# A change to a kernel

A Trainium2 kernel in raw Bass. Each change is traced through the code before it is run; then its result is given, and at the end why.

## The inputs

From the reference program:

~~~python
kernel_name = 'mk_metaformer_d4_conv_nchw256_r4_b543c5'
~~~

The reference program's inputs, by name, type and shape:

~~~text
x: float32 [8, 64, 32, 32]
L0_conv_bn_gamma: float32 [64]
L0_conv_bn_beta: float32 [64]
L0_conv_wk: float32 [64, 64]
L0_conv_bk: float32 [64]
L0_conv_wq: float32 [64, 64]
L0_conv_bq: float32 [64]
L0_conv_wv: float32 [64, 64]
L0_conv_bv: float32 [64]
L0_conv_w_fc1: float32 [2, 2]
L0_conv_b_fc1: float32 [2]
L0_conv_w_fc2: float32 [2, 2]
L0_conv_b_fc2: float32 [2]
L0_conv_w_se: float32 [2]
L0_conv_b_se: float32 []
L0_conv_w_rep: float32 [64, 64]
L0_conv_b_rep: float32 [64]
L0_ffn_gate_w: float32 [64, 16]
L0_ffn_gate_b: float32 [16]
L0_ffn_w1: float32 [16, 64, 128]
L0_ffn_w2: float32 [16, 64, 128]
L0_ffn_w3: float32 [16, 128, 64]
L1_conv_w1: float32 [16, 64]
L1_conv_w2: float32 [64, 16]
L1_conv_w_exp: float32 [8, 16]
L1_conv_weight: float32 [8, 64, 64, 3, 3]
L1_ffn_Wg: float32 [64, 8]
L1_ffn_bg: float32 [8]
L1_ffn_W1: float32 [8, 64, 256]
L1_ffn_b1: float32 [8, 256]
L1_ffn_W2: float32 [8, 256, 64]
L1_ffn_b2: float32 [8, 64]
L2_conv_conv_w: float32 [16, 64]
L2_conv_conv_b: float32 [16]
L2_conv_conv_k_w: float32 []
L2_conv_conv_k_b: float32 []
L2_conv_conv_k2_w: float32 []
L2_conv_conv_k2_b: float32 []
L2_conv_conv_kernel_w: float32 [25]
L2_conv_conv_kernel_b: float32 [25]
L2_conv_conv_kernel2_w: float32 [9]
L2_conv_conv_kernel2_b: float32 [9]
L2_conv_fuse_w: float32 [32, 16]
L2_conv_fuse_b: float32 [32]
L2_conv_adap_b: float32 [16]
L2_conv_atrous_b: float32 [16]
L2_ffn_Wg: float32 [64, 8]
L2_ffn_bg: float32 [8]
L2_ffn_W1: float32 [8, 64, 256]
L2_ffn_b1: float32 [8, 256]
L2_ffn_W2: float32 [8, 256, 64]
L2_ffn_b2: float32 [8, 64]
L3_conv_offset_w: float32 [18, 64, 3, 3]
L3_conv_offset_b: float32 [18]
L3_conv_deform_w: float32 [64, 64, 3, 3]
L3_conv_gn_gamma: float32 [64]
L3_conv_gn_beta: float32 [64]
L3_ffn_gate_w: float32 [64, 16]
L3_ffn_gate_b: float32 [16]
L3_ffn_w1: float32 [16, 64, 128]
L3_ffn_w2: float32 [16, 64, 128]
L3_ffn_w3: float32 [16, 128, 64]
~~~

## The kernel

This version passes the check below. Parts that the changes do not touch are left out, as marked.

~~~python
from contextlib import ExitStack
import numpy as np
import concourse.bass as bass
from concourse import mybir
ALU = mybir.AluOpType
ACT = mybir.ActivationFunctionType
F32 = mybir.dt.float32
F32R = mybir.dt.float32r
AX = mybir.AxisListType
P = 128
B, C, H, W = 8, 64, 32, 32
HALVES = 2
IMAGES = B // HALVES
PIX = H * W
N = IMAGES * PIX
TILES = N // P
BANK = 512
HEADS = 2
HK = C // HEADS
CM = 16
class Mixture:
    def __init__(self, experts, hidden):
        self.experts, self.hidden = experts, hidden
SWIGLU = Mixture(experts=16, hidden=128)
GELU = Mixture(experts=8, hidden=256)
CHUNK = BANK
CHUNKS = N // CHUNK
CHUNK_TILES = CHUNK // P
LOWEST = -3.0e38
LN_TILES = 4
def spread(ap, axis, count):
    shape = list(ap.shape)
    shape.insert(axis, count)
    return ap.unsqueeze(axis).broadcast_to(shape)
def layer_norm(k, turn, eps, loads, router=None, stats=None):
    nc, x, xn = k.nc, k.x, k.xn
    WIDE = LN_TILES * P
    STEPS = N // WIDE
    ROWS = LN_TILES * HALVES
    t = turn * STEPS
    s, g = k.ln, k.gt
    with ExitStack() as ctx:
        def sb(name, shape):
            return ctx.enter_context(nc.sbuf_tensor(f"ln{turn}_{name}", shape, F32))
        def ps(name, shape):
            return ctx.enter_context(nc.psum_tensor(f"ln{turn}_{name}", shape, F32))
# ... lines 47 to 52 left out
        if router:
            top_two, w, tokens = router
# ... lines 55 to 57 left out
        def _(sp):
            if turn == 0:
                for j in range(1, IMAGES):
                    load_image(k, sp, j)
            for to, source, semaphore in loads:
                sp.dma_start(to, source).then_inc(semaphore, 16)
        def cols(i):
            return slice(i * WIDE, (i + 1) * WIDE)
# ... lines 66 to 71 left out
        def _(pe):
            def means(i):
                if i >= 2:
                    pe.wait_ge(s.squared, t + i - 1)
                if turn == 0:
# ... lines 77 to 89 left out
            def scales(i):
# ... lines 91 to 93 left out
                for q in range(LN_TILES):
                    last = pe.matmul(wide[:, i % 2, q * P:(q + 1) * P], k.rows[:, q * P:(q + 1) * P],
# ... lines 96 to 104 left out
            if turn == 0:
                pe.wait_ge(k.constants, k.constants_all)
            staggered(means, variances, scales, *([route] if router else []))
            if turn == 0:
                pe.wait_ge(k.more_constants, 16 * 2)
        @block.scalar
        def _(act):
# ... lines 112 to 123 left out
            def highs(i):
                act.wait_ge(s.normed, t + i + 1)
                act.copy(tokens[0][:, cols(i)], xn[:, cols(i)]).then_inc(g.high, 1)
            staggered(squares, deviations, *([highs] if router else []))
        if router:
            @block.gpsimd
            def _(pool):
                size = w.first.shape[1]
                pieces = [slice(i * size // STEPS, (i + 1) * size // STEPS) for i in range(STEPS)]
                pool.wait_ge(w.loaded, w.all)
                for i in range(STEPS):
                    pool.tensor_copy(w.high[:, pieces[i]], w.first[:, pieces[i]]).then_inc(g.w_high, 1)
                for i in range(STEPS):
                    pool.wait_ge(g.w_high, k.mixtures * STEPS + i + 1)
                    pool.tensor_tensor(w.low[:, pieces[i]], w.first[:, pieces[i]],
                                       w.high[:, pieces[i]].bitcast(F32), ALU.subtract)
                    pool.wait_ge(g.high, k.mixtures * STEPS + i + 1)
                    pool.tensor_tensor(tokens[1][:, cols(i)], xn[:, cols(i)],
                                       tokens[0][:, cols(i)].bitcast(F32), ALU.subtract)
        @block.vector
        def _(dve):
# ... lines 145 to 149 left out
            def norm(i):
                dve.wait_ge(s.centred, t + i + 1)
                dve.wait_ge(s.wide, t + i + 1)
                dve.tensor_tensor(xn[:, cols(i)], xn[:, cols(i)], wide[:, i % 2, :],
                                  ALU.mult).then_inc(s.normed, 1)
# ... lines 155 to 170 left out
class TopTwo:
    STEPS = 17
    def __init__(self, k, ctx, m):
        def sb(name, shape):
            return ctx.enter_context(k.nc.sbuf_tensor(f"gt{k.mixtures}_{name}", shape, F32))
# ... lines 176 to 186 left out
    def pick(self, dve, i):
        k, E, T = self.k, self.experts, self.tiles
# ... lines 189 to 192 left out
        self.done(dve, dve.tensor_tensor(rank[:], equal[:], spread(k.countdown[:, 0:E], 1, T), ALU.mult))
        self.done(dve, dve.tensor_reduce(place[:], rank[:], AX.X, ALU.max))
        self.done(dve, dve.tensor_tensor(hot[:], rank[:], spread(place[:], 2, E), ALU.is_equal))
        if i == 0:
            self.done(dve, dve.scalar_tensor_tensor(out=logits[:], in0=hot[:], scalar=LOWEST, in1=logits[:],
                                                    op0=ALU.mult, op1=ALU.add))
        else:
            dve.tensor_tensor(self.small[:, 0, :], best[:], self.best[0][:], ALU.subtract).then_inc(k.gt.gap, 1)
    def exponential(self, act):
        act.wait_ge(self.k.gt.gap, self.k.mixtures + 1)
        act.activation(self.small[:, 1, :], self.small[:, 0, :], ACT.Exp).then_inc(self.k.gt.exp, 1)
    def gates(self, dve):
        k, E, T, small = self.k, self.experts, self.tiles, self.small
        dve.wait_ge(k.gt.exp, k.mixtures + 1)
        self.done(dve, dve.tensor_scalar(small[:, 2, :], small[:, 1, :], 1.0, None, ALU.add))
        self.done(dve, dve.reciprocal(small[:, 3, :], small[:, 2, :]))
        self.done(dve, dve.tensor_tensor(small[:, 2, :], small[:, 1, :], small[:, 3, :], ALU.mult))
        self.done(dve, dve.tensor_tensor(self.equal[:], self.one_hot[0][:], spread(small[:, 3, :], 2, E), ALU.mult))
        self.done(dve, dve.tensor_tensor(self.rank[:], self.one_hot[1][:], spread(small[:, 2, :], 2, E), ALU.mult))
        self.done(dve, dve.tensor_tensor(k.gate[:, 0:T * E].rearrange("p (t e) -> p t e", e=E), self.equal[:],
                                         self.rank[:], ALU.add))
        assert self.step == (k.mixtures + 1) * self.STEPS
def half(h):
    return slice(h * C, (h + 1) * C)
def chunk(i):
    return slice(i * CHUNK, (i + 1) * CHUNK)
class Gates:
    SLOTS = 4
    def __init__(self, k, ctx, E, name):
        self.k, self.E, self.s = k, E, k.mx
        self.spread = ctx.enter_context(k.nc.sbuf_tensor(name + "gates", [P, self.SLOTS, CHUNK], F32))
        self.own = k.gate[:, 0:HALVES * TILES * E].rearrange("p (t w) -> p t w", w=HALVES * E)
        self.rows = k.xn[0:HALVES * E, :]
        self.board = k.board[0:HALVES * E, :]
    def turn(self, pe, i, turned):
        for q in range(CHUNK_TILES):
            last = pe.transpose(turned[0:HALVES * self.E, q * P:(q + 1) * P],
                                self.own[:, i * CHUNK_TILES + q, :], self.k.identity[:])
        last.then_inc(self.s.turned.semaphore, 1)
    def keep(self, act, i, turned):
        self.s.turned.wait(act, i + 1)
        act.copy(self.rows[:, chunk(i)], turned[0:HALVES * self.E, :]).then_inc(self.s.rows.semaphore, 1)
    def post(self, sp, i):
        self.s.rows.wait(sp, i + 1)
        sp.dma_start(self.board[:, chunk(i)], self.rows[:, chunk(i)]).then_inc(self.s.posted.semaphore, 16)
    def spread_out(self, sp, n):
        i, e = n // self.E, n % self.E
        if e == 0:
            self.s.posted.wait(sp, 16 * (i + 1))
        if n >= self.SLOTS:
            self.s.gated.wait(sp, n - self.SLOTS + 1)
        for h in range(HALVES):
            row = h * self.E + e
            sp.dma_start(self.spread[half(h), n % self.SLOTS, :],
                         self.board[row, chunk(i)].partition_broadcast(C)).then_inc(
                             self.s.gate[n % self.SLOTS].semaphore, 16)
    def wait(self, dve, n):
        self.s.gate[n % self.SLOTS].wait(dve, 16 * HALVES * (n // self.SLOTS + 1))
    def serve(self, sp, last_layer):
        k, s, E = self.k, self.s, self.E
        self.post(sp, 0)
        for n in range(CHUNKS * E):
            i, e = n // E, n % E
            self.spread_out(sp, n)
            if e == E // 2 and i + 1 < CHUNKS:
                self.post(sp, i + 1)
            if last_layer and e == E // 2 and i >= 1:
                self.store(sp, i - 1)
        if last_layer:
            self.store(sp, CHUNKS - 1)
            sp.wait_ge(k.stored, 16 * HALVES * CHUNKS)
    def store(self, sp, i):
        k = self.k
        self.s.added.wait(sp, self.E * (i + 1))
        j, at = i * CHUNK // PIX, i * CHUNK % PIX
        for h in range(HALVES):
            sp.dma_start(k.out[h * IMAGES + j, :, at:at + CHUNK], k.x[half(h), chunk(i)]).then_inc(k.stored, 16)
    def count(self):
        s, steps = self.s, CHUNKS * self.E
        for gate in s.gate:
            gate.base += 16 * HALVES * (steps // self.SLOTS)
        for signal, count in ((s.turned, CHUNKS), (s.rows, CHUNKS), (s.posted, 16 * CHUNKS), (s.gated, steps),
                              (s.added, steps)):
            signal.base += count
# ... lines 277 to 290 stand in the diff
        return ctx.enter_context(nc.sbuf_tensor(name + n, shape, F32))
# ... lines 292 to 325 stand in the diff
                s.gated.wait(pe, n - 1 if e != TURN_AT + 1 or i + 1 >= CHUNKS else n)
            if e == TURN_AT + 2 and i + 1 < CHUNKS:
                s.rows.wait(pe, i + 2)
            for h in range(HALVES):
# ... lines 330 to 364 stand in the diff
            if n >= GATED:
                s.added.wait(dve, n - GATED + 1)
            dve.tensor_tensor(gated[:, n % GATED, :], out[:, slot(n), :], gates.spread[:, n % gates.SLOTS, :],
                              ALU.mult).then_inc(s.gated.semaphore, 1)
# ... lines 369 to 379 stand in the diff
            s.gated.wait(pool, n + 1)
            if n >= 1:
                s.added.wait(pool, n)
            place = x[:, chunk(n // E)]
            pool.tensor_tensor(place, place, gated[:, n % GATED, :], ALU.add).then_inc(s.added.semaphore, 1)
    @block.sync
# ... lines 386 to 398 stand in the diff
    def sb(n, shape):
        return ctx.enter_context(nc.sbuf_tensor(name + n, shape, F32))
# ... lines 401 to 456 stand in the diff
            e = n % E
            s.third.wait(dve, n + 1)
# ... lines 459 to 465 stand in the diff
            top_two.pick(dve, i)
        top_two.gates(dve)
        for n in range(STEPS):
            gate(n)
    @block.gpsimd
    def _(pool):
        for n in range(STEPS):
            s.gated.wait(pool, n + 1)
            if n >= 1:
                s.added.wait(pool, n)
            place = x[:, chunk(n // E)]
            pool.tensor_tensor(place, place, gated[:, n % GATED, :], ALU.add).then_inc(s.added.semaphore, 1)
    @block.sync
    def _(sp):
        gates.serve(sp, last_layer)
    gates.count()
    for signal, count in ((s.first, STEPS * F), (s.act, STEPS * F), (s.third, STEPS)):
        signal.base += count
def conv0(k, layer, turn):
    nc, x, xn, s = k.nc, k.x, k.xn, k.c0
    QUADS = HALVES * HEADS
    GROUP = 4
    GROUPS = TILES // GROUP
    with ExitStack() as ctx:
        def sb(name, shape):
            return ctx.enter_context(nc.sbuf_tensor("c0_" + name, shape, F32))
        wk, wqv, cols = sb("wk", [P, P]), sb("wqv", [P, 2 * P]), sb("cols", [P, 5])
        bqv, wrep, fc = sb("bqv", [P, 2 * P]), sb("wrep", [HK, HEADS * C]), sb("fc", [1, 14])
        halves, quads, heads = sb("halves", [P, P]), sb("quads", [P, QUADS]), sb("heads", [P, P])
        gamma, beta, bk, b_rep, b_se = (cols[:, i:i + 1] for i in range(5))
        loads = layer_loads(k, [(wk, "c0_wk"), (wqv, "c0_wqv"), (cols, "c0_cols"), (wrep, "c0_wrep"), (fc, "c0_fc"),
                  (halves, "halves"), (quads, "quads"), (heads, "heads")], [(bqv, "c0_bqv")])
        assert LN_TILES * P == BANK
        stats = sb("stats", [P, N // BANK, 6])
        layer_norm(k, turn, 1e-6, loads, stats=stats)
        batch_norm(k, stats, halves, gamma, beta)
        key = sb("key", [P, N])
        qv = sb("qv", [P, TILES, 2 * P])
        key_t = sb("key_t", [P, TILES, P])
        query = sb("query", [P, N])
        key_max, key_sum = sb("key_max", [P, IMAGES]), sb("key_sum", [P, IMAGES])
        key_scale = sb("key_scale", [P, IMAGES])
        q_max, q_sum = sb("q_max", [P, TILES, QUADS]), sb("q_sum", [P, TILES, QUADS])
        context, rows = sb("context", [P, IMAGES, HK]), sb("rows", [P, IMAGES])
        tiny = sb("tiny", [1, 8, 2 * HALVES * IMAGES * HEADS])
        gate_row = sb("gate_row", [1, IMAGES * P])
        context_t = sb("context_t", [HK, IMAGES, P])
        matrix = sb("matrix", [P, IMAGES, P])
        ps = ctx.enter_context(nc.psum_tensor("c0_ps", [P, 8, BANK], F32))
        key_ps = ps[:, 0:2, :]
        block = ctx.enter_context(nc.Block())
        def q_quarter(r):
            return qv[:, r * 8:(r + 1) * 8, 0:P].rearrange("p t (g c) -> p t g c", c=HK)
        @block.tensor
        def _(pe):
            for c in range(N // BANK):
                if c >= 2:
                    pe.wait_ge(s.key, c - 1)
                pe.matmul(ps[:, c % 2, :], wk[:], xn[:, c * BANK:(c + 1) * BANK],
                          start=True, stop=True).then_inc(s.key_ps, 1)
            for g in range(GROUPS):
                if g >= 2:
                    pe.wait_ge(s.qv, g - 1)
                for t in range(GROUP):
                    tile = g * GROUP + t
                    last = pe.matmul(ps[:, 2 + 2 * (g % 2) + t // 2, (t % 2) * 2 * P:(t % 2 + 1) * 2 * P],
                                     xn[:, tile * P:(tile + 1) * P], wqv[:], start=True, stop=True)
                last.then_inc(s.qv_ps, 1)
            for g in range(2 * GROUPS):
                if g < GROUPS:
                    pe.wait_ge(s.key_exp, g // 2 + 1)
                else:
                    pe.wait_ge(s.q_soft, (g - GROUPS) // 2 + 1)
                if g >= 2:
                    pe.wait_ge(s.turned, g - 1)
                for t in range(GROUP):
# ... lines 542 to 545 left out
                if g == GROUPS + 1:
                    pe.wait_ge(s.turned, GROUPS)
# ... lines 548 to 555 left out
            for j in range(IMAGES):
                last = pe.matmul(ps[0:1, 1, j * QUADS:(j + 1) * QUADS], rows[:, j:j + 1], quads[:],
# ... lines 558 to 577 left out
            pe.wait_ge(s.turned, 2 * GROUPS)
# ... lines 579 to 590 left out
        def _(act):
# ... lines 592 to 603 left out
            for g in range(2 * GROUPS):
# ... lines 605 to 607 left out
                act.copy(to, ps[:, 6 + g % 2, :]).then_inc(s.turned, 1)
# ... lines 609 to 611 left out
        def _(dve):
# ... lines 613 to 631 left out
            for r in range(4):
# ... lines 633 to 635 left out
                dve.tensor_tensor(q_quarter(r), q_quarter(r), spread(q_max[:, r * 8:(r + 1) * 8, :], 3, HK),
                                  ALU.mult).then_inc(s.q_soft, 1)
# ... lines 638 to 641 left out
            for g in range(QUADS):
                q = slice(g * HK, (g + 1) * HK)
                last = dve.tensor_tensor(context[q], product[q, :, q], spread(key_scale[q, :], 2, HK), ALU.mult)
            done(last)
            dve.tensor_reduce(rows[:], context[:], AX.X, ALU.add).then_inc(s.small, 1)
# ... lines 647 to 650 left out
            for i, (wo, bo) in enumerate(((0, 4), (6, 10))):
                w4 = fc[:, wo:wo + 4].rearrange("p (m n) -> p m n", n=HEADS)
                prod = tiny[:, 1, 0:32].rearrange("p (t m n) -> p t m n", m=HEADS, n=HEADS)
                done(dve.tensor_tensor(prod, spread(source.rearrange("p (t n) -> p t n", n=HEADS), 2, HEADS),
                                       spread(w4, 1, BT), ALU.mult))
# ... lines 656 to 668 left out
            done(dve.tensor_tensor(tiny[:, 1, 0:16].rearrange("p (t n) -> p t n", n=HEADS),
                                   tiny[:, 7, 0:16].rearrange("p (t n) -> p t n", n=HEADS),
                                   spread(fc[:, 12:14], 1, BT), ALU.mult))
# ... lines 672 to 674 left out
            dve.tensor_tensor(context[:], context[:], spread(ps[:, 1, 32:32 + IMAGES], 2, HK),
                              ALU.mult).then_inc(s.small, 1)
# ... lines 677 to 680 left out
            for h in range(HALVES):
                q = slice(h * C, (h + 1) * C)
# ... lines 683 to 690 left out
    return turn + 1
def batch_norm(k, stats, halves, gamma, beta):
    nc, xn, s = k.nc, k.xn, k.bn
    with ExitStack() as ctx:
        own = ctx.enter_context(nc.sbuf_tensor("bn_own", [P, 4], F32))
        both = ctx.enter_context(nc.sbuf_tensor("bn_both", [P, 8], F32))
        ps = ctx.enter_context(nc.psum_tensor("bn_ps", [P, 2], F32))
        block = ctx.enter_context(nc.Block())
        @block.tensor
        def _(pe):
            pe.wait_ge(s.own, 1)
            pe.wait_ge(k.fetched_sem, k.fetched)
            pe.matmul(ps[:], halves[:], own[:, 0:2], start=True, stop=True).then_inc(s.both, 1)
# ... lines 704 to 709 left out
        def _(dve):
# ... lines 711 to 716 left out
            done(dve.bn_aggr(own[:, 2:4], stats[:]))
            dve.tensor_copy(own[:, 0:1], own[:, 2:3])
            dve.scalar_tensor_tensor(out=own[:, 1:2], in0=own[:, 2:3], scalar=own[:, 2:3], in1=own[:, 3:4],
                                     op0=ALU.mult, op1=ALU.add).then_inc(s.own, 1)
            dve.wait_ge(s.both, 1)
            done(dve.tensor_copy(both[:, 0:2], ps[:]))
            dve.scalar_tensor_tensor(out=both[:, 2:3], in0=both[:, 0:1], scalar=both[:, 0:1], in1=both[:, 1:2],
                                     op0=ALU.mult, op1=ALU.subtract).then_inc(s.neg_var, 1)
            dve.wait_ge(s.dev, 1)
            done(dve.reciprocal(both[:, 4:5], both[:, 3:4]))
            done(dve.tensor_tensor(both[:, 5:6], both[:, 4:5], gamma, ALU.mult))
            done(dve.tensor_tensor(both[:, 6:7], both[:, 0:1], both[:, 5:6], ALU.mult))
            done(dve.tensor_tensor(both[:, 7:8], beta, both[:, 6:7], ALU.subtract))
            dve.tensor_scalar(xn[:], xn[:], both[:, 5:6], both[:, 7:8], ALU.mult, ALU.add)
def conv1(k, layer, turn):
    nc, x, xn, s = k.nc, k.x, k.xn, k.c1
    EXPERTS, RED, POOL, TAPS = 8, 16, 4, 9
# ... lines 734 to 739 left out
    with ExitStack() as ctx:
        def sb(name, shape):
            return ctx.enter_context(nc.sbuf_tensor("c1_" + name, shape, F32))
# ... lines 743 to 746 left out
        layer_norm(k, turn, 1e-6, loads)
# ... lines 748 to 755 left out
        ps = ctx.enter_context(nc.psum_tensor("c1_ps", [P, RING, BANK], F32))
# ... lines 757 to 795 left out
        def _(dve):
# ... lines 797 to 807 left out
            done(dve.tensor_scalar(cell_mean[:].rearrange("p j c -> p (j c)"), tiny[:, 64:128],
                                   1.0 / (CELL * CELL), None, ALU.mult))
            dve.wait_ge(k.fetched_sem, k.fetched)
            done(dve.tensor_tensor(product[:], spread(cell_mean[:], 2, EXPERTS),
                                   spread(wexp[:].rearrange("p (k c) -> p k c", c=CELLS), 1, IMAGES), ALU.mult))
            done(dve.tensor_reduce(expert[:], product[:], AX.X, ALU.add))
            dve.tensor_tensor(expert[:], expert[:], spread(tiny[:, 0:IMAGES], 2, EXPERTS),
                              ALU.mult).then_inc(s.logit, 1)
            dve.wait_ge(s.routing, 1)
            dve.wait_ge(s.cleared, 2)
            for j in range(IMAGES):
                done(dve.tensor_scalar(mixed[:, j], weight[:, 0], routing[:, j, 0:1], None, ALU.mult))
                for e in range(1, EXPERTS - 1):
                    done(dve.scalar_tensor_tensor(out=mixed[:, j], in0=weight[:, e], scalar=routing[:, j, e:e + 1],
                                                  in1=mixed[:, j], op0=ALU.mult, op1=ALU.add))
                e = EXPERTS - 1
                for h in range(HALVES):
                    q = slice(h * C, (h + 1) * C)
                    last = dve.scalar_tensor_tensor(out=kernel[q, j, :, q], in0=by_tap(weight[q, e]),
                                                    scalar=routing[q, j, e:e + 1], in1=by_tap(mixed[q, j]),
                                                    op0=ALU.mult, op1=ALU.add)
# ... lines 829 to 833 left out
    return turn + 1
def conv2(k, layer, turn):
    nc, x, xn, s = k.nc, k.x, k.xn, k.c2
    K, TAPS, A, ATAPS = 5, 25, 3, 9
# ... lines 838 to 840 left out
    with ExitStack() as ctx:
        def sb(name, shape):
            return ctx.enter_context(nc.sbuf_tensor("c2_" + name, shape, F32))
        w, cols = sb("w", [P, Q]), sb("cols", [P, 4])
        row = sb("row", [P, 2 * TAPS + 2 * ATAPS + 4])
# ... lines 846 to 848 left out
        layer_norm(k, turn, 1e-6, loads)
# ... lines 850 to 858 left out
        def _(pe):
# ... lines 860 to 871 left out
            for c in range(2 * IMAGES):
                j, y = c // 2, (c % 2) * HALF
                q = slice(j * Q, (j + 1) * Q)
# ... lines 875 to 913 left out
        def _(dve):
# ... lines 915 to 923 left out
            for o, n, b in ((0, TAPS, 0), (TAPS, ATAPS, 2 * TAPS)):
                scalars = 2 * (TAPS + ATAPS) + (0 if o == 0 else 2)
                done(dve.scalar_tensor_tensor(out=raw[:, o:o + n], in0=row[:, b:b + n], scalar=g[:],
                                              in1=row[:, b + n:b + 2 * n], op0=ALU.mult, op1=ALU.add))
                last = dve.tensor_scalar(taps[:, o:o + n], raw[:, o:o + n], row[:, scalars:scalars + 1],
                                         row[:, scalars + 1:scalars + 2], ALU.mult, ALU.add)
# ... lines 930 to 932 left out
            for t in range(TAPS):
                view = f[:, t // K:t // K + H, t % K:t % K + W]
                if t == 0:
                    ins = dve.tensor_scalar(near[:], view, taps[:, 0:1], adap_b, ALU.mult, ALU.add)
                else:
                    dve.wait_ge(s.near, t)
                    ins = dve.scalar_tensor_tensor(out=near[:], in0=view, scalar=taps[:, t:t + 1], in1=near[:],
                                                   op0=ALU.mult, op1=ALU.add)
# ... lines 941 to 946 left out
    return turn + 1
TAPS = 9
TILE_ROWS = P // W
# ... lines 950 to 952 left out
TAP_GROUP = 3
def conv3(k, layer, turn):
# ... lines 955 to 958 left out
    with ExitStack() as ctx:
        def sb(name, shape, dt=F32):
            return ctx.enter_context(nc.sbuf_tensor("c3_" + name, shape, dt))
# ... lines 962 to 968 left out
        layer_norm(k, turn, 1e-6, loads)
# ... lines 970 to 972 left out
        sums = sb("sums", [P, TILES, HALVES, C])
# ... lines 974 to 982 left out
    return turn + 1
def start_at_one(k, semaphores):
    with ExitStack() as ctx:
        block = ctx.enter_context(k.nc.Block())
        @block.sync
        def _(sp):
            for semaphore in semaphores:
                sp.sem_inc(semaphore, 1)
def offsets(k, PAD, HALF, w_off, off_b, coords, flag):
# ... lines 992 to 995 left out
    with ExitStack() as ctx:
# ... lines 997 to 999 left out
        off = ctx.enter_context(nc.sbuf_tensor("c3_off", [ROWS, N], F32))
        reach = ctx.enter_context(nc.sbuf_tensor("c3_reach", [P, 4], F32))
        most = ctx.enter_context(nc.sbuf_tensor("c3_most", [1, 4], F32))
        ps = ctx.enter_context(nc.psum_tensor("c3_off_ps", [P, 2, BANK], F32))
        turned = ctx.enter_context(nc.psum_tensor("c3_turned", [P, 4, BANK], F32))
# ... lines 1005 to 1027 left out
        def _(pe):
# ... lines 1029 to 1040 left out
            for t in range(TILES):
                pe.wait_ge(s.off, t * P // BANK + 1)
                last = pe.transpose(turned[:, t // PER_BANK, (t % PER_BANK) * ROWS:(t % PER_BANK + 1) * ROWS],
                                    off[:, t * P:(t + 1) * P], k.identity[0:ROWS, 0:ROWS])
                if t % PER_BANK == PER_BANK - 1:
                    last.then_inc(s.turned, 1)
# ... lines 1047 to 1049 left out
        def _(dve):
# ... lines 1051 to 1063 left out
            for c in range(N // BANK):
                dve.wait_ge(s.off_high, c + 1)
                own = off[:, c * BANK:(c + 1) * BANK]
                dve.tensor_tensor(own, own, ps[LOW_ROW:LOW_ROW + ROWS, c % 2, :], ALU.add).then_inc(s.off, 1)
            dve.wait_ge(s.turned, TILES // PER_BANK)
            rows = coords[:].rearrange("p t (n c) -> p t n c", c=2)[:, :, :, 0]
            for b in range(TILES // PER_BANK):
                last = dve.tensor_copy(coords[:, b * PER_BANK:(b + 1) * PER_BANK, :],
                                       turned[:, b, 0:PER_BANK * ROWS].rearrange("p (t r) -> p t r", r=ROWS))
            done(last)
            dve.tensor_reduce(reach[:, 0:1], rows, AX.XY, ALU.max)
            done(dve.tensor_reduce(reach[:, 1:2], rows, AX.XY, ALU.min))
            dve.scalar_tensor_tensor(out=reach[:, 2:3], in0=reach[:, 1:2], scalar=-1.0, in1=reach[:, 0:1],
                                     op0=ALU.mult, op1=ALU.max).then_inc(s.reach, 1)
# ... lines 1078 to 1081 left out
def sample(k, name, s, blocks, w_deform, coords, base, ints, sums, flag):
    nc, xn = k.nc, k.xn
    items = [(ty, h, q0, q1) for ty in range(QTILES) for h in range(HALVES) for q0, q1 in blocks[ty]]
    first = [i == 0 or items[i - 1][:2] != it[:2] for i, it in enumerate(items)]
    last_of = [i + 1 == len(items) or items[i + 1][:2] != it[:2] for i, it in enumerate(items)]
    G = TAPS // TAP_GROUP
    ITEMS, STEPS, SUMS, VALUES = len(items), len(items) * G, HALVES * QTILES, XTILES * G
    VCOLS = TAP_GROUP * C
    RMAX = max(q1 - q0 + 1 for _, _, q0, q1 in items) * TILE_ROWS
    EDGE = REACH + 1
    assert ITEMS % 2 == 0 and STEPS % 2 == 0
    with ExitStack() as ctx:
        def sb(nm, shape, dt=F32):
            return ctx.enter_context(nc.sbuf_tensor(f"c3_{name}_{nm}", shape, dt))
# ... lines 1096 to 1100 left out
        weights = sb("weights", [P, 2, TAP_GROUP, RMAX * W])
        matrix = sb("matrix", [P, 2, TAP_GROUP, RMAX * W])
        turned = ctx.enter_context(nc.psum_tensor(f"c3_{name}_turned", [P, 2, TAP_GROUP, BANK], F32))
# ... lines 1104 to 1116 left out
        def _(pe):
# ... lines 1118 to 1126 left out
            def turn(j, n):
                q0, q1 = items[n // G][2:]
                pe.wait_ge(s.weights, 1 + j * STEPS + n + 1)
                pe.wait_ge(s.matrix, 1 + j * STEPS + max(n - 1, 0))
                for t in range(TAP_GROUP):
                    for q in range(q1 - q0 + 1):
                        last = pe.transpose(turned[:, n % 2, t, q * P:(q + 1) * P],
                                            weights[:, n % 2, t, q * P:(q + 1) * P], k.identity[:])
                last.then_inc(s.turned, 1)
            def multiply(j, n):
                i, g = n // G, n % G
                ty, h, q0, q1 = items[i]
                pe.wait_ge(s.matrix, 1 + j * STEPS + n + 1)
                tile = ty * HALVES + h
                if g == 0 and first[i]:
                    pe.wait_ge(s.summed, 1 + j * SUMS + max(tile - 1, 0))
                for t in range(TAP_GROUP):
                    for q in range(q1 - q0 + 1):
                        last = pe.matmul(sum_ps[:, tile % 2, 0:C], matrix[:, n % 2, t, q * P:(q + 1) * P],
                                         values[:, q0 + q, g, h * VCOLS + t * C:h * VCOLS + (t + 1) * C],
                                         start=(g == 0 and first[i] and t == 0 and q == 0),
                                         stop=(g == G - 1 and last_of[i] and t == TAP_GROUP - 1 and q == q1 - q0))
                last.then_inc(s.used, 1)
            def body(j):
                values_of(j)
                pe.wait_ge(s.values, 1 + (j + 1) * VALUES)
                for n in range(STEPS):
                    turn(j, n)
                    if n > 0:
                        multiply(j, n - 1)
                multiply(j, STEPS - 1)
            run(pe, body)
        @block.scalar
        def _(act):
            def body(j):
# ... lines 1162 to 1166 left out
                for n in range(STEPS):
                    q0, q1 = items[n // G][2:]
                    width = (q1 - q0 + 1) * P
                    act.wait_ge(s.turned, 1 + j * STEPS + n + 1)
                    act.wait_ge(s.used, 1 + j * STEPS + max(n - 1, 0))
                    act.copy(matrix[:, n % 2, :, 0:width], turned[:, n % 2, :, 0:width]).then_inc(s.matrix, 1)
            run(act, body)
        @block.gpsimd
        def _(pool):
            def body(j):
                pool.wait_ge(s.position, 1 + j + 1)
                for i, (ty, h, q0, q1) in enumerate(items):
                    pool.wait_ge(s.hats, 1 + j * ITEMS + max(i - 1, 0))
                    own = position[:, ty, h * 2 * TAPS:(h + 1) * 2 * TAPS].rearrange("p (t c) -> p t c", c=2)
                    rows = (q1 - q0 + 1) * TILE_ROWS
                    start = H + (q0 - ty) * TILE_ROWS - REACH
                    pool.tensor_tensor(dist[:, i % 2, :, 0:W], spread(own[:, :, 1], 2, W),
                                       spread(ints[:, H:H + W], 1, TAPS), ALU.subtract)
                    pool.tensor_tensor(dist[:, i % 2, :, W:W + rows], spread(own[:, :, 0], 2, rows),
                                       spread(ints[:, start:start + rows], 1, TAPS),
# ... lines 1187 to 1189 left out
        def _(dve):
            def body(j):
# ... lines 1192 to 1194 left out
                def negate(i):
                    dve.wait_ge(s.dist, 1 + j * ITEMS + i + 1)
                    dve.wait_ge(s.weights, 1 + j * STEPS + G * max(i - 1, 0))
                    own = dist[:, i % 2, :, 0:used(i)]
                    dve.scalar_tensor_tensor(out=hats[:, i % 2, :, 0:used(i)], in0=own, scalar=-1.0, in1=own,
                                             op0=ALU.mult, op1=ALU.min).then_inc(s.hats, 1)
# ... lines 1201 to 1204 left out
                def weigh(n):
                    i, g = n // G, n % G
                    rows = used(i) - W
                    own = hats[:, i % 2, g * TAP_GROUP:(g + 1) * TAP_GROUP, :]
                    dve.wait_ge(s.hatted, 1 + j * ITEMS + i + 1)
                    dve.wait_ge(s.turned, 1 + j * STEPS + max(n - 1, 0))
                    dve.tensor_tensor(
                        weights[:, n % 2, :, 0:rows * W].rearrange("p t (r c) -> p t r c", c=W),
                        spread(own[:, :, W:W + rows], 3, W), spread(own[:, :, 0:W], 2, rows),
                        ALU.mult).then_inc(s.weights, 1)
                def keep(i):
                    ty, h = items[i][:2]
                    dve.wait_ge(s.used, 1 + j * STEPS + (i + 1) * G)
                    place = sums[:, bass.ds(j * QTILES + ty, 1), h, :].rearrange("p o c -> p (o c)")
                    source = sum_ps[:, (ty * HALVES + h) % 2, 0:C]
                    if flag is None:
                        dve.tensor_scalar(place, source, 1.0, None, ALU.mult).then_inc(s.summed, 1)
                    else:
                        dve.tensor_tensor(place, place, source, ALU.add).then_inc(s.summed, 1)
                dve.wait_ge(s.values_ps, 1 + j * VALUES)
                dve.tensor_scalar(staged[:, EDGE * W:(EDGE + H) * W], xn[:, bass.ds(j * PIX, PIX)], 1.0, None,
                                  ALU.mult).then_inc(s.staged, 1)
# ... lines 1227 to 1231 left out
                for i in range(ITEMS):
# ... lines 1233 to 1238 left out
                    if i > 0 and last_of[i - 1]:
                        keep(i - 1)
                    weigh(G * i + 2)
                keep(ITEMS - 1)
            for edge in (slice(0, EDGE * W), slice((EDGE + H) * W, (EDGE + H + EDGE) * W)):
                dve.memset(staged[:, edge], 0.0)
            run(dve, body)
def group_norm(k, sums, pairs, gamma, beta):
    nc, x, s = k.nc, k.x, k.c3
    STATS = PIX // BANK
    with ExitStack() as ctx:
        def sb(name, shape):
            return ctx.enter_context(nc.sbuf_tensor("gn_" + name, shape, F32))
        y = sb("y", [P, N])
        stats, own = sb("stats", [P, IMAGES * STATS, 6]), sb("own", [P, IMAGES, 4])
        group = sb("group", [P, 7, IMAGES])
        ps = ctx.enter_context(nc.psum_tensor("gn_ps", [P, 2, BANK], F32))
# ... lines 1256 to 1258 left out
        def _(pe):
# ... lines 1260 to 1266 left out
            pe.wait_ge(s.own, 1)
            pe.matmul(mean_ps[:], pairs[:], own[:, :, 0:2], start=True, stop=True).then_inc(s.group, 1)
# ... lines 1269 to 1280 left out
        def _(dve):
# ... lines 1282 to 1290 left out
            for j in range(IMAGES):
                last = dve.bn_aggr(own[:, j, 2:4], stats[:, j * STATS:(j + 1) * STATS, :])
            done(last)
            dve.tensor_copy(own[:, :, 0], own[:, :, 2])
            done(dve.tensor_tensor(own[:, :, 1], own[:, :, 2], own[:, :, 2], ALU.mult))
            dve.tensor_tensor(own[:, :, 1], own[:, :, 1], own[:, :, 3], ALU.add).then_inc(s.own, 1)
            dve.wait_ge(s.group, 1)
            done(dve.tensor_copy(group[:, 0:2], mean_ps[:].rearrange("p j c -> p c j")))
            done(dve.tensor_tensor(group[:, 3], group[:, 0], group[:, 0], ALU.mult))
# ... lines 1300 to 1302 left out
            done(dve.tensor_scalar(group[:, 5], group[:, 4], gamma, None, ALU.mult))
            done(dve.tensor_tensor(group[:, 4], group[:, 0], group[:, 5], ALU.mult))
            dve.tensor_scalar(group[:, 6], group[:, 4], -1.0, beta, ALU.mult, ALU.add).then_inc(s.affine, 1)
# ... lines 1306 to 1313 left out
def load_first(k):
    nc = k.nc
    with ExitStack() as ctx:
        block = ctx.enter_context(nc.Block())
        @block.sync
        def _(sp):
            sp.dma_start(k.centring[:], k.ins["centring"]).then_inc(k.constants, 16)
            load_image(k, sp, 0)
            for to, name in ((k.shifted, "shifted"), (k.rows, "rows")):
# ... lines 1323 to 1331 left out
def layer_loads(k, copies, rows):
    k.fetched += 16 * (len(copies) + len(rows))
    loads = [(to[:], k.ins[name], k.fetched_sem) for to, name in copies]
    loads += [(to[:], k.ins[name].partition_broadcast(P), k.fetched_sem) for to, name in rows]
# ... lines 1336 to 1339 left out
def mixture_loads(k, layer):
# ... lines 1341 to 1343 left out
    E = m.experts
    w.first = w.first_room[:, 0:2 * P * E]
    w.router = w.router_room[:, 0:HALVES * E]
    w.router_bias = w.router_bias_room[:, 0:E]
    copies = [(w.first[0:C], ins[f"f{layer}_first"]), (w.first[C:P], ins[f"f{layer}_first"]),
              (w.second[:], ins[f"f{layer}_second"]), (w.router, ins[f"f{layer}_router"]),
              (w.router_bias, ins[f"f{layer}_router_bias"].partition_broadcast(P))]
    if not swiglu:
        copies += [(w.bias1[:], ins[f"f{layer}_bias1"]),
                   (w.bias2[:], ins[f"f{layer}_bias2"])]
    w.all += 16 * len(copies)
    return [(to, source, w.loaded) for to, source in copies]
def ffn(k, layer, turn, last_layer):
# ... lines 1357 to 1359 left out
    with ExitStack() as ctx:
        def split(name, columns):
            return [ctx.enter_context(k.nc.sbuf_tensor(f"{name}_{part}{layer}", [P, columns], F32R))
                    for part in ("high", "low")]
        tokens = split("tokens", N)
        w.high, w.low = split("first", 2 * P * m.experts)
        top_two = TopTwo(k, ctx, m)
        layer_norm(k, turn, 1e-5, pending_loads(k), router=(top_two, w, tokens))
        (mixture_swiglu if swiglu else mixture_gelu)(k, ctx, w, tokens, top_two, last_layer)
# ... lines 1369 to 1391 left out
class Counted:
    def __init__(self, semaphore):
        self.semaphore, self.base = semaphore, 0
    def wait(self, engine, count):
        engine.wait_ge(self.semaphore, self.base + count)
class MixtureSignals:
    def __init__(self, new):
        self.turned = Counted(new("mx_turned"))
        self.rows = Counted(new("mx_rows"))
        self.posted = Counted(new("mx_posted"))
        self.gate = [Counted(new(f"mx_gate{i}")) for i in range(Gates.SLOTS)]
        self.first = Counted(new("mx_first"))
        self.act = Counted(new("mx_act"))
        self.second = Counted(new("mx_second"))
        self.hidden = Counted(new("mx_hidden"))
        self.third = Counted(new("mx_third"))
        self.gated = Counted(new("mx_gated"))
        self.added = Counted(new("mx_added"))
class BatchNormSignals:
    def __init__(self, new):
        self.stats = new("bn_stats")
        self.own = new("bn_own")
        self.both = new("bn_both")
# ... lines 1415 to 1417 left out
class Conv0Signals:
    def __init__(self, new):
# ... lines 1420 to 1430 left out
        self.turned = new("c0_turned")
# ... lines 1432 to 1466 left out
class Conv3Signals:
    def __init__(self, new):
# ... lines 1469 to 1477 left out
        self.turned = new("c3_turned")
# ... lines 1479 to 1483 left out
        self.own = new("c3_own")
# ... lines 1485 to 1490 left out
class SampleSignals:
    def __init__(self, new, name):
# ... lines 1493 to 1499 left out
        self.weights = new(f"{name}_weights")
        self.turned = new(f"{name}_turned")
# ... lines 1502 to 1504 left out
        self.all = [self.staged, self.position, self.values_ps, self.values, self.dist, self.hats, self.hatted,
                    self.weights, self.turned, self.matrix, self.used, self.summed]
def build(nc, ins, out, plan):
    with ExitStack() as ctx:
        def sb(name, shape, dt=F32):
            return ctx.enter_context(nc.sbuf_tensor(name, shape, dt))
        def new(name):
            return ctx.enter_context(nc.semaphore(name))
# ... lines 1513 to 1516 left out
        k.gate = sb("gate", [P, HALVES * TILES * SWIGLU.experts])
# ... lines 1518 to 1521 left out
        k.rows = sb("rows", [HALVES * LN_TILES, LN_TILES * P])
# ... lines 1523 to 1526 left out
        k.stored = ctx.enter_context(nc.semaphore("stored"))
# ... lines 1528 to 1532 left out
        k.w.second = sb("w_second", [P, C * SWIGLU.experts])
# ... lines 1534 to 1536 left out
        k.w.bias2 = sb("w_bias2", [P, GELU.experts])
        k.w.loaded = ctx.enter_context(nc.semaphore("w_loaded"))
        k.w.all = 0
        k.mixtures = 0
        k.fetched_sem = ctx.enter_context(nc.semaphore("fetched"))
# ... lines 1542 to 1552 left out
        turn = 0
        ready = None
        for place, (what, layer) in enumerate(plan):
# ... lines 1556 to 1558 left out
            if what == "ffn":
                ffn(k, layer, turn, last_layer=(place == len(plan) - 1))
                turn += 1
            else:
                turn = what(k, layer, turn)
def lay_out(inputs):
# ... lines 1565 to 1569 left out
    c = {
# ... lines 1571 to 1574 left out
        "rows": np.repeat(np.eye(HALVES * LN_TILES, dtype=np.float32), C, axis=1),
# ... lines 1576 to 1615 left out
    at = np.arange(P)
# ... lines 1617 to 1621 left out
    for layer in (0, 3):
        p = f"L{layer}_ffn_"
        E = SWIGLU.experts
        first = np.stack([f(p + "w1"), f(p + "w2")], axis=1)
        c[f"f{layer}_first"] = first.transpose(2, 0, 1, 3).reshape(C, E * 2 * P)
# ... lines 1627 to 1631 left out
        E = GELU.experts
# ... lines 1633 to 1651 left out
~~~

## The check

Each version is built for the chip and then run in the instruction-level simulator with its race detector on. The run must end, and the outputs must be finite and agree with the reference within bounds. A version can fail by a data race, a semaphore race, a deadlock, NaN or inf, wrong values, a read of memory that it has not written, or a refusal by the build. The simulator fills memory that was never written with NaN and refuses most reads of bytes that still belong to an earlier tile.

## Change 1, to the kernel above

~~~diff
--- before.py
+++ after.py
@@ -277,14 +277,15 @@
 def split_product(pe, out, weights, w_own, tokens, t_own):
     for p, (w, t) in enumerate(((0, 0), (0, 1), (1, 0))):
         for h in range(HALVES):
-            last = pe.matmul(out[:, h, :], weights[w][half(h), w_own], tokens[t][half(h), t_own],
+            last = pe.matmul(out[h], weights[w][half(h), w_own], tokens[t][half(h), t_own],
                              start=(p == 0), stop=(p == 2))
     return last
 def mixture_swiglu(k, ctx, w, tokens, top_two, last_layer):
     nc, x, s = k.nc, k.x, k.mx
     E = SWIGLU.experts
-    SECOND, HIDDEN, OUT, GATED = 2, 2, 2, 3
+    BANKS, HIDDEN, OUT, GATED = 3, 4, 2, 3
     STEPS = CHUNKS * E
+    UNITS = STEPS * HALVES
     name = f"mx{k.mixtures}_"
     weights = (w.high, w.low)
     def sb(n, shape):
@@ -292,34 +293,36 @@
     def ps(n, shape):
         return ctx.enter_context(nc.psum_tensor(name + n, shape, F32))
     hidden, gated = sb("hidden", [P, HIDDEN, HALVES, CHUNK]), sb("gated", [P, GATED, CHUNK])
-    first, second = ps("first", [P, HALVES, CHUNK]), ps("second", [P, SECOND, HALVES, CHUNK])
+    first, second = ps("first", [P, BANKS, CHUNK]), ps("second", [P, BANKS, CHUNK])
     out = ps("out", [P, OUT, CHUNK])
     gates = Gates(k, ctx, E, name)
     block = ctx.enter_context(nc.Block())
-    TURN_AT = 2
+    TURN_AT = 3
     def slot(n):
         i, e = n // E, n % E
         turns = min(CHUNKS - 1, i + (1 if e > TURN_AT else 0))
         return (n + turns + 1) % OUT
     def turn_slot(i):
         return 0 if i == 0 else (slot((i - 1) * E + TURN_AT) + 1) % OUT
+    def banks(tile, n):
+        return [tile[:, (HALVES * n + h) % BANKS, :] for h in range(HALVES)]
     @block.tensor
     def _(pe):
         def first_layer(n):
             e = n % E
             if n >= 1:
-                s.act.wait(pe, n)
-            split_product(pe, first, weights, slice(2 * e * P, (2 * e + 1) * P),
+                s.act.wait(pe, HALVES * n + HALVES - BANKS)
+            split_product(pe, banks(first, n), weights, slice(2 * e * P, (2 * e + 1) * P),
                           tokens, chunk(n // E)).then_inc(s.first.semaphore, 1)
         def second_layer(n):
             e = n % E
-            if n >= SECOND:
-                s.hidden.wait(pe, n - SECOND + 1)
-            split_product(pe, second[:, n % SECOND], weights, slice((2 * e + 1) * P, (2 * e + 2) * P),
+            if n >= 1:
+                s.hidden.wait(pe, HALVES * n + HALVES - BANKS)
+            split_product(pe, banks(second, n), weights, slice((2 * e + 1) * P, (2 * e + 2) * P),
                           tokens, chunk(n // E)).then_inc(s.second.semaphore, 1)
         def third_layer(n):
             i, e = n // E, n % E
-            s.hidden.wait(pe, n + 1)
+            s.hidden.wait(pe, HALVES * (n + 1))
             if n == 0:
                 s.rows.wait(pe, 1)
             if n >= 2:
@@ -330,35 +333,42 @@
                 last = pe.matmul(out[half(h), slot(n), :], w.second[:, e * C:(e + 1) * C],
                                  hidden[:, n % HIDDEN, h, :], start=True, stop=True)
             last.then_inc(s.third.semaphore, 1)
+            if e == TURN_AT and i + 1 < CHUNKS:
+                s.gated.wait(pe, n)
+                gates.turn(pe, i + 1, out[:, turn_slot(i + 1), :])
         pe.wait_ge(k.gt.step, (k.mixtures + 1) * TopTwo.STEPS)
         gates.turn(pe, 0, out[:, turn_slot(0), :])
-        for n in range(STEPS):
-            first_layer(n)
-            second_layer(n)
-            if n >= 1:
+        for n in range(0, STEPS, 2):
+            for own in (n, n + 1):
+                first_layer(own)
+                second_layer(own)
+            if n >= 2:
+                third_layer(n - 2)
                 third_layer(n - 1)
-                if (n - 1) % E == TURN_AT and (n - 1) // E + 1 < CHUNKS:
-                    s.gated.wait(pe, n - 1)
-                    gates.turn(pe, (n - 1) // E + 1, out[:, turn_slot((n - 1) // E + 1), :])
+        third_layer(STEPS - 2)
         third_layer(STEPS - 1)
     @block.scalar
     def _(act):
         top_two.exponential(act)
         gates.keep(act, 0, out[:, turn_slot(0), :])
         for n in range(STEPS):
-            s.first.wait(act, n + 1)
-            if n >= HIDDEN:
-                s.third.wait(act, n - HIDDEN + 1)
-            act.activation(hidden[:, n % HIDDEN], first[:], ACT.Silu).then_inc(s.act.semaphore, 1)
-            if n % E == TURN_AT + 1 and n // E + 1 < CHUNKS:
+            for h in range(HALVES):
+                if h == 0:
+                    s.first.wait(act, n + 1)
+                    if n >= HIDDEN:
+                        s.third.wait(act, n - HIDDEN + 1)
+                act.activation(hidden[:, n % HIDDEN, h, :], banks(first, n)[h], ACT.Silu).then_inc(s.act.semaphore, 1)
+            if n % E == TURN_AT + 2 and n // E + 1 < CHUNKS:
                 gates.keep(act, n // E + 1, out[:, turn_slot(n // E + 1), :])
     @block.vector
     def _(dve):
         def multiply(n):
-            s.act.wait(dve, n + 1)
-            s.second.wait(dve, n + 1)
-            own = hidden[:, n % HIDDEN]
-            dve.tensor_tensor(own, second[:, n % SECOND], own, ALU.mult).then_inc(s.hidden.semaphore, 1)
+            for h in range(HALVES):
+                s.act.wait(dve, HALVES * n + h + 1)
+                if h == 0:
+                    s.second.wait(dve, n + 1)
+                own = hidden[:, n % HIDDEN, h, :]
+                dve.tensor_tensor(own, banks(second, n)[h], own, ALU.mult).then_inc(s.hidden.semaphore, 1)
         def gate(n):
             s.third.wait(dve, n + 1)
             gates.wait(dve, n)
@@ -369,11 +379,14 @@
         for i in range(2):
             top_two.pick(dve, i)
         top_two.gates(dve)
-        for n in range(STEPS):
+        for n in range(0, STEPS, 2):
+            if n >= 4:
+                gate(n - 4)
+                gate(n - 3)
             multiply(n)
-            if n >= 1:
-                gate(n - 1)
-        gate(STEPS - 1)
+            multiply(n + 1)
+        for n in range(STEPS - 4, STEPS):
+            gate(n)
     @block.gpsimd
     def _(pool):
         for n in range(STEPS):
@@ -386,13 +399,13 @@
     def _(sp):
         gates.serve(sp, last_layer)
     gates.count()
-    for signal, count in ((s.first, STEPS), (s.act, STEPS), (s.second, STEPS), (s.hidden, STEPS), (s.third, STEPS)):
+    for signal, count in ((s.first, STEPS), (s.act, UNITS), (s.second, STEPS), (s.hidden, UNITS), (s.third, STEPS)):
         signal.base += count
 def mixture_gelu(k, ctx, w, tokens, top_two, last_layer):
     nc, x, s = k.nc, k.x, k.mx
     E = GELU.experts
     F = GELU.hidden // P
-    HIDDEN, OUT, GATED = 2, 2, 3
+    BLOCKS, HIDDEN, OUT, GATED = 3, 4, 2, 3
     STEPS = CHUNKS * E
     name = f"mx{k.mixtures}_"
     weights = (w.high, w.low)
@@ -401,56 +414,67 @@
     def ps(n, shape):
         return ctx.enter_context(nc.psum_tensor(name + n, shape, F32))
     hidden, gated = sb("hidden", [P, HIDDEN, F, HALVES, CHUNK]), sb("gated", [P, GATED, CHUNK])
-    first, out = ps("first", [P, F, HALVES, CHUNK]), ps("out", [P, OUT, CHUNK])
-    turned = ps("turned", [P, CHUNK])
+    first, out = ps("first", [P, BLOCKS, HALVES, CHUNK]), ps("out", [P, OUT, CHUNK])
     gates = Gates(k, ctx, E, name)
     block = ctx.enter_context(nc.Block())
+    TURN_AT = 3
+    def slot(n):
+        i, e = n // E, n % E
+        turns = min(CHUNKS - 1, i + (1 if e > TURN_AT else 0))
+        return (n + turns + 1) % OUT
+    def turn_slot(i):
+        return 0 if i == 0 else (slot((i - 1) * E + TURN_AT) + 1) % OUT
     @block.tensor
     def _(pe):
         def first_layer(n):
             e = n % E
             for f in range(F):
-                if n >= 1:
-                    s.act.wait(pe, (n - 1) * F + f + 1)
-                split_product(pe, first[:, f], weights, slice((e * F + f) * P, (e * F + f + 1) * P),
+                own = n * F + f
+                if own >= BLOCKS:
+                    s.act.wait(pe, own - BLOCKS + 1)
+                split_product(pe, [first[:, own % BLOCKS, h, :] for h in range(HALVES)], weights, slice((e * F + f) * P, (e * F + f + 1) * P),
                               tokens, chunk(n // E)).then_inc(s.first.semaphore, 1)
         def second_layer(n):
-            e = n % E
-            if n >= OUT:
-                s.gated.wait(pe, n - OUT + 1)
+            i, e = n // E, n % E
+            if n == 0:
+                s.rows.wait(pe, 1)
+            if n >= 2:
+                s.gated.wait(pe, n - 1 if e != TURN_AT + 1 or i + 1 >= CHUNKS else n)
+            if e == TURN_AT + 2 and i + 1 < CHUNKS:
+                s.rows.wait(pe, i + 2)
             for f in range(F):
                 s.act.wait(pe, n * F + f + 1)
                 for h in range(HALVES):
-                    last = pe.matmul(out[half(h), n % OUT, :], w.second[:, (e * F + f) * C:(e * F + f + 1) * C],
+                    last = pe.matmul(out[half(h), slot(n), :], w.second[:, (e * F + f) * C:(e * F + f + 1) * C],
                                      hidden[:, n % HIDDEN, f, h, :], start=(f == 0), stop=(f == F - 1))
             last.then_inc(s.third.semaphore, 1)
-        def turn(i):
-            if i >= 1:
-                s.rows.wait(pe, i)
-            gates.turn(pe, i, turned)
+            if e == TURN_AT and i + 1 < CHUNKS:
+                s.gated.wait(pe, n)
+                gates.turn(pe, i + 1, out[:, turn_slot(i + 1), :])
         pe.wait_ge(k.gt.step, (k.mixtures + 1) * TopTwo.STEPS)
-        turn(0)
-        for n in range(STEPS):
+        gates.turn(pe, 0, out[:, turn_slot(0), :])
+        for n in range(0, STEPS, 2):
             first_layer(n)
-            if n >= 1:
+            first_layer(n + 1)
+            if n >= 2:
+                second_layer(n - 2)
                 second_layer(n - 1)
-            if n % E == 1 and n // E + 1 < CHUNKS:
-                turn(n // E + 1)
+        second_layer(STEPS - 2)
         second_layer(STEPS - 1)
     @block.scalar
     def _(act):
         top_two.exponential(act)
-        gates.keep(act, 0, turned)
+        gates.keep(act, 0, out[:, turn_slot(0), :])
         for n in range(STEPS):
             e = n % E
             for f in range(F):
                 s.first.wait(act, n * F + f + 1)
                 if n >= HIDDEN and f == 0:
                     s.third.wait(act, n - HIDDEN + 1)
-                act.activation(hidden[:, n % HIDDEN, f], first[:, f], ACT.Gelu,
+                act.activation(hidden[:, n % HIDDEN, f], first[:, (n * F + f) % BLOCKS], ACT.Gelu,
                                bias=w.bias1[:, e * F + f:e * F + f + 1]).then_inc(s.act.semaphore, 1)
-            if n % E == 2 and n // E + 1 < CHUNKS:
-                gates.keep(act, n // E + 1, turned)
+            if n % E == TURN_AT + 2 and n // E + 1 < CHUNKS:
+                gates.keep(act, n // E + 1, out[:, turn_slot(n // E + 1), :])
     @block.vector
     def _(dve):
         def gate(n):
@@ -459,7 +483,7 @@
             gates.wait(dve, n)
             if n >= GATED:
                 s.added.wait(dve, n - GATED + 1)
-            dve.scalar_tensor_tensor(out=gated[:, n % GATED, :], in0=out[:, n % OUT, :], scalar=w.bias2[:, e:e + 1],
+            dve.scalar_tensor_tensor(out=gated[:, n % GATED, :], in0=out[:, slot(n), :], scalar=w.bias2[:, e:e + 1],
                                      in1=gates.spread[:, n % gates.SLOTS, :], op0=ALU.add,
                                      op1=ALU.mult).then_inc(s.gated.semaphore, 1)
         for i in range(2):
~~~

### Trace

1. The diff, in order.
 - `split_product`: `out[:, h, :]` becomes `out[h]`, a list of APs.
 - swiglu constants: `first` and `second` become rings of 3 banks, HIDDEN 2 to 4, TURN_AT 2 to 3; `act` and `hidden` count halves (UNITS).
 - swiglu PE: pairs of steps; the gate transpose moves inside `third_layer`.
 - swiglu ACT: one activation per half; `keep` at e=5.
 - swiglu DVE: multiply per half; gates trail by four steps.
 - gelu: `first` a ring of 3 two-bank blocks, HIDDEN 4, bank `turned` dropped, slots shared with `out` as in swiglu; PE in pairs; `keep` at e=5; the gate reads `slot(n)`.

2. Space. PSUM swiglu: 3+3+2 = 8 banks (before 2+4+2 = 8). PSUM gelu: 3·2+2 = 8 (before 4+2+1 = 7), the same eight that swiglu already takes beside the shared `TopTwo`. SBUF: `hidden` grows by 8 KiB in swiglu to 16 and by 16 KiB in gelu to 32. Large swiglu pieces: x 16, xn 16, tokens 32, high/low 32, first_room 16, second 4, gates 8, gated 6, hidden 16, gate 4, `TopTwo` about 20, near 170 KiB. Gelu has high/low 16 and half the router width, so it is near 165. About 208 KiB is usable. Some constants are left out, so no exact total exists, but the margin is wide.

3. `split_product` callers. The four printed calls all pass lists. `banks(first, n)[h]` is a [P,512] slice in one bank; gelu passes `first[:, own % BLOCKS, h, :]`. Shapes match a [128,512] product. A caller in an unprinted line cannot be judged.

4. Is a `first` bank overwritten too early in swiglu? Step n uses units 2n, 2n+1 in banks modulo 3; the earlier holders are units 2n-3 and 2n-2. The wait `HALVES * n + HALVES - BANKS` is 2n-1, so units 0..2n-2 are consumed. n=1: units 2,3 in banks 2,0; act≥1 frees bank 0. n=2: banks 1,2, units 1 and 2 gone at act≥3. n=127: act≥253, units through 252. The ACT increment is on the reading activation itself, so PE never writes a bank that ACT is reading.

5. `second`: the same arithmetic on `hidden`, incremented by the multiply that reads `banks(second, n)[h]`. The first half waits `s.second` n+1, which follows the last matmul; the Trainium skill states that matmuls complete in program order, so both halves are ready. The two halves use different row tiles but different banks; a bank's next user is behind a semaphore.

6. `hidden` in swiglu, ring of 4. ACT writes slot n%4 after `third` ≥ n-3, meaning third layers 0..n-4 ended; those followed `hidden` ≥ 2(n-3), so DVE's in-place writes are ordered too. The half h=1 has no wait of its own, but it follows h=0's wait on the same queue. DVE waits act ≥ 2n+h+1. PE reads after hidden ≥ 2(n+1). Each stage has its line.

7. `out` slots with TURN_AT=3. Turn 0 in 0; slot(0..3) = 1,0,1,0; turn 1 in (0+1)%2 = 1; slot(4) = (4+1+1)%2 = 0; slot(5) = 1.
 - Turn 1 replaces step 2's bank: `s.gated.wait(pe, n)` at n=3 means gates 0..2.
 - Step 4 replaces step 3: the e==TURN_AT+1 branch waits gated ≥ 4.
 - Step 5 replaces the turn: e==TURN_AT+2 waits rows ≥ 2.
 - Step 6 replaces step 4: gated ≥ 5.
 - Across n=15 to 16, turns stays 1, so slots alternate. In the last chunk turns is held at 7 and no turn is made.

8. Does swiglu deadlock, now that gates trail by four?
 - Pair 0: first(1) needs act≥1, second(1) needs hidden≥1; ACT and DVE give these from step 0 after `keep` 0.
 - Pair 2: third(0) needs rows≥1, already from `keep`; third(1) needs hidden≥4.
 - Pair 4: second(5) needs hidden≥9, multiply(4,0); DVE first runs gate(0), gate(1), whose third layers ended pair 2. first(5) needs act≥9; act(4) needs third≥1. Then third(2) needs gated≥1 and third(3) gated≥2, both done.
 - The turn after third(3) needs gated≥3, gate(2), which DVE reaches in loop 6 after multiply(4) and (5). Those need only first/second of 4 and 5, issued before, and act(5), which needs third≥2. Thus PE's wait ends.

9. After it: ACT runs `keep(1)` after act(5) and waits turned≥2, supplied by that turn; first(5) preceded it. Pair 6: first(6) needs act≥11, unit (5,0), before `keep`. first(7) needs act≥13, after `keep`. second(7) needs hidden≥13, multiply(6,0), behind gate(2), gate(3); third(3) is issued before the turn. third(4) gated≥4, third(5) rows≥2: both met. In general third(n-1) needs gate(n-3), at the head of DVE's loop n. Tail: loop 126 does gates 122,123; third(125) needs gated≥124, met; third(126) needs gate 124, which follows multiply(127) without needing third(126). It ends.

10. SP: `post(1)` at e=8 waits rows≥2, made around e=5. `spread_out(8)` needs gated≥5. No cycle. In gelu E=8, so `post(1)` comes at e=4, and SP holds spreads 5 onward until `keep(1)`. Can `keep(1)` need spread 5? It needs act(5) and the turn: third≥2 and gate(2), spread 2 only. Spread 4 was issued before the post, after gated≥1. No cycle.

11. Gelu PE ring: unit own waits act ≥ own-2, freeing unit own-3 of the same block. Largest need in pair n: own=2n+3, act≥2n+1, unit (n,0), which needs third≥n-3, ended in pair n-2. Pair 4 then turns after second(3) with gated≥3; DVE's gelu loop gates in order with no lag. Pair 6: own 15 needs act≥13, unit (6,0), after `keep(1)`, whose turn is done. second(4), (5) use the waits of step 7.

12. Gelu data. Removed `turn` carried `rows.wait(i)`; its replacement is rows≥1 at n=0 and rows≥i+2 at e=5, for the bank the turn used. The Gelu activation reads block (nF+f)%3 as PE wrote it. The f=0/f=1 accumulation stays within `out` slot(n): halves on partitions 0–63 and 64–127, separate quadrants, and the turn comes after f=1. The gate reads the same `slot(n)`, one PSUM input plus SBUF.

13. Counters. `s.act` and `s.hidden` bases advance by UNITS=256 in swiglu, matching two increments a step; gelu bases are unchanged, and `first` and `act` match STEPS·F. `turned` and `rows` still make 8 per mixture (turn 0 plus seven). Each semaphore has one incrementing engine, except DMA ones untouched.

14. Weighing: no place followed to a fault. The riskiest access is the transpose into `out`'s shared bank, closed by `s.gated.wait(pe, n)` and `s.rows.wait(pe, i + 2)`; the riskiest wait is that one against lagging gates, which step 8 resolves. Residual doubt is space and unprinted callers. The forecast is a pass.

Verdict before the run: it passes the check (chance of passing: 89 in 100).

### Result

The version passed the check. It also gave the right result on a Trainium2 chip.

## Why change 1 passed

A near version failed with a data race:

~~~text
PsumBankConflict: PSUM bank conflict (core 0): PE WRITE(mx0_first) and the earlier PE WRITE(mx0_first) both use PSUM bank 0, partitions 0-31, and nothing orders them: the earlier instruction is PE instruction #358 and engine PE is only synchronized with PE instructions through #349. PSUM collision: two Tensor Engine matmuls from different row tiles (stationary operands at SBUF partitions 0 and 64, tiling mode 64x128) write the same PSUM bank quadrant (partitions 0-127 and 0-127) without ordering. The PE array runs different row tiles of one tiling mode concurrently; on trn2 this is NRT error 1004 (PSUM_COLLISION) at 4 or more fp32 columns per matmul and silently wrong sums at 1-2 columns.
[cut]
~~~

From that version to this one:

~~~diff
--- before.py
+++ after.py
@@ -311,5 +311,5 @@
         def first_layer(n):
             e = n % E
-            if n >= 2:
+            if n >= 1:
                 s.act.wait(pe, HALVES * n + HALVES - BANKS)
             split_product(pe, banks(first, n), weights, slice(2 * e * P, (2 * e + 1) * P),
@@ -317,5 +317,5 @@
         def second_layer(n):
             e = n % E
-            if n >= 2:
+            if n >= 1:
                 s.hidden.wait(pe, HALVES * n + HALVES - BANKS)
             split_product(pe, banks(second, n), weights, slice((2 * e + 1) * P, (2 * e + 2) * P),
~~~

The easy place to break is the second trip of the three-bank rings. `banks` puts unit `HALVES * n + h` in bank modulo `BANKS` = 3. Step 0 fills banks 0 and 1, and step 1 fills banks 2 and 0. Bank 0 therefore passes from half 0, whose weights start at partition 0, to half 1, whose weights start at partition 64: another row tile.

The guard is `if n >= 1:` with `s.act.wait(pe, HALVES * n + HALVES - BANKS)`, which is act≥1 at n=1. The activation that gives that count comes after `s.first.wait(act, n + 1)`, which follows the last matmul of step 0, and it is itself the read of bank 0. The one wait thus orders both the old writes and the old read before the new write. `second` has the same guard through `s.hidden`.

The near version had `if n >= 2:`, so step 1 started with neither wait. Its message names bank 0 of `mx0_first`, PE against PE, with stationary operands at partitions 0 and 64: that handover. Likely the pair is step 0, h=0 against step 1, h=1. The deciding rule, that different row tiles may not write one bank together, is in the Trainium skill's PSUM page and in the message. The lost order against the ACT read, and the matching fault in `second`, do not appear in the printed part of that message, which is cut.

The trace in hindsight. The forecast was right. One count is false: step 3 speaks of four printed calls of `split_product`, but the new version prints three, two in swiglu and one in gelu; all three pass lists, so its conclusion stands.

Step 4 decided it: "n=1: units 2,3 in banks 2,0; act≥1 frees bank 0" is the very handover that the near version left open. That step argued only from the ACT read. Step 5 added that the halves use different row tiles and that "a bank's next user is behind a semaphore", which covers the PE-against-PE collision, though without saying that bank 0 changes row tile at n=1. Step 14 ranked the transpose into `out` as the riskiest access; the near run shows this ring to be at least as exposed.

Step 2's figure for `TopTwo` and step 3's remark on callers rested on left-out lines; the passing build settles that the kernel fits.

To carry over. When a PSUM buffer becomes a ring of an odd number of banks shared by two row tiles, find the first trip on which a bank passes to the other tile, and check that the reuse wait is already active on that trip and follows the earlier tile's matmuls.
